# A change to a kernel

A Trainium2 kernel in Tile for eight cores. Each change is traced through the code before it is run; then its result is given, and at the end why.

## The inputs

From the reference program:

~~~python
kernel_name = 'mk_rec_standalone_d1_rec_r8_585824'
_drawn_inputs = setup_float32
def setup_float32(seed: int=0):
    np.random.seed(seed)
    _w = jnp.asarray
    def _rec_inputs():
        import jax
        import jax.numpy as jnp
        _rk = jax.random.key(0)
        r_x = -0.000154596 + 0.999967 * jax.random.normal(jax.random.fold_in(_rk, 1), (2048, 64, 128), jnp.float32)
        return r_x
    r_x = _rec_inputs()
    def _L0_rec_setup():
        import jax, jax.numpy as jnp
        import numpy as np
        B, F, E = (2048, 64, 128)
        ATT_D, HEADS = (32, 4)
        def _split_heads(t):
            b, f, _ = t.shape
            return t.reshape(b, f, HEADS, ATT_D).transpose(2, 0, 1, 3)
        key = jax.random.key(0)
        k0, k1, k2, k3, k4 = jax.random.split(key, 5)
        return {'x': jax.random.normal(k0, (B, F, E), dtype=jnp.float32), 'W_query': jax.random.normal(k1, (E, ATT_D * HEADS), dtype=jnp.float32) * 0.05, 'W_key': jax.random.normal(k2, (E, ATT_D * HEADS), dtype=jnp.float32) * 0.05, 'W_value': jax.random.normal(k3, (E, ATT_D * HEADS), dtype=jnp.float32) * 0.05, 'W_res': jax.random.normal(k4, (E, ATT_D * HEADS), dtype=jnp.float32) * 0.05}
    _L0_rec_all = _L0_rec_setup()
    _L0_rec_in = {k: v for k, v in _L0_rec_all.items() if k in ('W_query', 'W_key', 'W_value', 'W_res')}
    del _L0_rec_all
    return {'r_x': r_x, 'L0_rec_W_query': _L0_rec_in['W_query'], 'L0_rec_W_key': _L0_rec_in['W_key'], 'L0_rec_W_value': _L0_rec_in['W_value'], 'L0_rec_W_res': _L0_rec_in['W_res']}
def setup_float32(seed=0):
    import zlib
    import numpy as np
    out = dict(_drawn_inputs(seed))
    spreads = {}
    factors = {}
    for name, (base, spread) in spreads.items():
        noise = np.random.default_rng([zlib.crc32(name.encode()), seed]).standard_normal(out[name].shape)
        drawn = base * np.exp(spread * noise) if base else spread * noise
        out[name] = jnp.asarray(drawn.astype(out[name].dtype))
    for name, factor in factors.items():
        out[name] = (out[name] * factor).astype(out[name].dtype)
    return out
def setup_inputs():
    return {k: jnp.asarray(v).astype(jnp.bfloat16) for k, v in setup_float32(0).items()}
~~~

## The kernel

This version passes the check below.

~~~python
from concourse import bass, mybir
from concourse.libnrt import ArmIdentity
from concourse.kernels.custom_comms.operand import get_peer_info
from concourse.masks import make_identity
BF = mybir.dt.bfloat16
F32 = mybir.dt.float32
ACT = mybir.ActivationFunctionType
ALU = mybir.AluOpType
ENG = mybir.EngineType
NG = 16
NU = 2 * NG
CH = [[u] for u in range(NU)]
NC = len(CH)
CHUNK_OF = {u: c for c, us in enumerate(CH) for u in us}
S = 16
XPRE = 8
XLAG = 4
CRED = S // 2
XREM = 12
NF = 4
PAIR = 32
NCR = (NC - S) // CRED
CRED_AT = {12: (0, (1, 2, 3, 4)), 14: (0, (5, 6, 7)), 18: (1, (1, 2, 3, 4)), 20: (1, (5, 6, 7))}
_pa = {}
def peer(a, b):
    if not _pa:
        for k in range(128):
            arm = ArmIdentity(k, n=128)
            _pa[arm.logical] = arm.pa
    return get_peer_info(_pa[a], _pa[b])
def near_of(base):
    runs = [[], []]
    for r in range(1, 8):
        k = 0 if bin(peer(base + r, base).peer_dma_mask).count("1") == 16 else 1
        if runs[k] and runs[k][-1][1] == r:
            runs[k][-1][1] = r + 1
        else:
            runs[k].append([r, r + 1])
    return runs
def lanes(base, runs):
    return sum(bin(peer(base + r, base).peer_dma_mask).count("1") for a, b in runs for r in range(a, b))
def x_sender(base, g):
    near = [r for a, b in near_of(base)[0] for r in range(a, b)] or list(range(1, 8))
    return near[(g - XREM) % len(near)]
ORDER = """
W.4 T.0.0 W.1 TE.0.A T.1.1 Q.0.2 TEa.1.D K.0.3 TEb.1.D QE.0.A V.0.0 KE.0.A QM1.0 QYa.1.1 QYb.1.1 QM0.0 VE.0.A
T.2.2 S.0 QBa.1.A TE.2.D VB.0 QBb.1.A Ka.1.3 EX.0 Kb.1.3 V.1.0 KEa.1.D QXa.1.1 KEb.1.D QXb.1.1 K.2.2 QAa.1.D
VE.1.A AV.0 QAb.1.D KE.2.A Sa.1 VB.1 F0.0 Sb.1 EXa.1 R.0.3 F1a.0 Q.2.0 F1b.0 EXb.1 V.2.1 F2a.0 QE.2.A AVa.1
F2b.0 T.3.2 F3a.0 VE.2.A AVb.1 F3b.0 QM1.2 R.1.3 TE.3.A QM0.2 T.4.0 VB.2 F0.1 S.2 F1a.1 TE.4.A K.3.1 F1b.1
EX.2 Q.3.2 F2a.1 QY.4.0 F2b.1 F3a.1 QE.3.A F3b.1 AV.2 KE.3.A R.2.3 QM1.3 V.3.2 F0.2 QB.4.A QM0.3 K.4.1 F1a.2
VE.3.A S.3 F1b.2 KE.4.A T.5.0 F2a.2 VB.3 V.4.2 F2b.2 EX.3 QX.4.1 F3a.2 F3b.2 T.6.3 VE.4.D QA.4.A AV.3 TE.5.A
VB.4 R.3.2 F0.3 S.4 TE.6.A F1a.3 Q.5.1 F1b.3 EX.4 K.5.0 F2a.3 V.5.3 F2b.3 QE.5.A F3a.3 F3b.3 AV.4 KE.5.A R.4.2
QM1.5 Q.6.1 F0.4 VE.5.A QM0.5 K.6.0 F1a.4 QE.6.A S.5 VB.5 F1b.4 KE.6.A T.7.3 F2a.4 V.6.1 F2b.4 EX.5 R.5.0
F3a.4 F3b.4 T.8.2 QM1.6 QM0.6 TE.7.A AV.5 VE.6.D TE.8.A S.6 F0.5 Q.7.3 VB.6 F1a.5 EX.6 K.7.1 F1b.5 V.7.2 F2a.5
QE.7.A F2b.5 AV.6 F3a.5 KE.7.A F3b.5 R.6.0 QM1.7 Q.8.3 VE.7.A F0.6 QM0.7 K.8.1 F1a.6 QE.8.A S.7 VB.7 F1b.6
KE.8.A T.9.2 F2a.6 V.8.3 F2b.6 EX.7 R.7.1 F3a.6 F3b.6 T.10.0 QM1.8 QM0.8 TE.9.A AV.7 VE.8.D TE.10.A S.8 F0.7
Q.9.2 VB.8 F1a.7 EX.8 K.9.3 F1b.7 V.9.0 F2a.7 QE.9.A F2b.7 AV.8 F3a.7 KE.9.A F3b.7 R.8.1 QM1.9 VE.9.A Q.10.2
F0.8 QM0.9 K.10.3 F1a.8 QE.10.A S.9 VB.9 F1b.8 KE.10.A T.11.0 F2a.8 V.10.2 F2b.8 EX.9 R.9.3 F3a.8 F3b.8 T.12.1
QM1.10 QM0.10 TE.11.A AV.9 VE.10.D TE.12.A S.10 F0.9 Q.11.0 VB.10 F1a.9 EX.10 K.11.2 F1b.9 V.11.1 F2a.9
QE.11.A F2b.9 AV.10 F3a.9 KE.11.A F3b.9 Q.12.3 QM1.11 VE.11.A F0.10 R.10.0 QM0.11 K.12.2 F1a.10 QE.12.A S.11
VB.11 F1b.10 KE.12.A T.13.1 F2a.10 V.12.3 EX.11 F2b.10 R.11.2 F3a.10 F3b.10 T.14.0 QM1.12 QM0.12 TE.13.A AV.11
VE.12.D TE.14.A S.12 F0.11 Q.13.1 VB.12 EX.12 F1a.11 K.13.3 F1b.11 V.13.0 F2a.11 QE.13.A F2b.11 AV.12 F3a.11
KE.13.A F3b.11 R.12.2 QM1.13 VE.13.A Q.14.1 F0.12 QM0.13 K.14.3 F1.12 QE.14.A S.13 VB.13 KE.14.A T.15.0 F2.12
V.14.1 EX.13 R.13.3 QM1.14 T.16.2 F3.12 QM0.14 TE.15.A VE.14.D AV.13 TE.16.A S.14 F0.13 Q.15.0 VB.14 F1.13
EX.14 K.15.1 V.15.2 F2.13 QE.15.A AV.14 F3.13 KE.15.A R.14.3 QM1.15 Q.16.0 F0.14 VE.15.A QM0.15 K.16.1 F1.14
QE.16.A S.15 VB.15 KE.16.A T.17.2 F2.14 V.16.0 EX.15 R.15.1 QM1.16 T.18.3 F3.14 QM0.16 TE.17.A VE.16.D AV.15
TE.18.A S.16 F0.15 Q.17.2 VB.16 F1.15 EX.16 K.17.0 V.17.3 F2.15 QE.17.A AV.16 F3.15 KE.17.A R.16.1 QM1.17
Q.18.2 F0.16 VE.17.A QM0.17 K.18.0 F1.16 QE.18.A S.17 VB.17 KE.18.A T.19.3 F2.16 V.18.2 EX.17 R.17.0 QM1.18
T.20.1 F3.16 QM0.18 TE.19.A VE.18.D AV.17 TE.20.A S.18 F0.17 Q.19.3 VB.18 F1.17 EX.18 K.19.2 V.19.1 F2.17
QE.19.A AV.18 F3.17 KE.19.A R.18.0 QM1.19 Q.20.3 F0.18 VE.19.A QM0.19 K.20.2 F1.18 QE.20.A S.19 VB.19 KE.20.A
T.21.1 F2.18 V.20.3 EX.19 R.19.2 QM1.20 T.22.0 F3.18 QM0.20 TE.21.A VE.20.D AV.19 TE.22.A S.20 F0.19 Q.21.1
VB.20 F1.19 EX.20 K.21.3 V.21.0 F2.19 QE.21.A AV.20 F3.19 KE.21.A R.20.2 QM1.21 Q.22.1 F0.20 VE.21.A QM0.21
K.22.3 F1.20 QE.22.A S.21 VB.21 KE.22.A T.23.0 F2.20 V.22.1 EX.21 R.21.3 QM1.22 T.24.2 F3.20 QM0.22 TE.23.A
VE.22.D AV.21 TE.24.A S.22 F0.21 Q.23.0 VB.22 F1.21 EX.22 K.23.1 V.23.2 F2.21 QE.23.A AV.22 F3.21 KE.23.A
R.22.3 QM1.23 Q.24.0 F0.22 VE.23.A QM0.23 K.24.1 F1.22 QE.24.A S.23 VB.23 KE.24.A T.25.2 F2.22 V.24.0 EX.23
R.23.1 QM1.24 T.26.3 F3.22 QM0.24 TE.25.A VE.24.D AV.23 TE.26.A S.24 F0.23 Q.25.2 VB.24 F1.23 EX.24 K.25.0
V.25.3 F2.23 QE.25.A AV.24 F3.23 KE.25.A R.24.1 QM1.25 Q.26.2 F0.24 VE.25.A QM0.25 K.26.0 F1.24 QE.26.A S.25
VB.25 KE.26.A T.27.3 F2.24 V.26.2 EX.25 R.25.0 QM1.26 T.28.1 F3.24 QM0.26 TE.27.A VE.26.D AV.25 TE.28.A S.26
F0.25 Q.27.3 VB.26 F1.25 EX.26 K.27.2 V.27.1 F2.25 QE.27.A AV.26 F3.25 KE.27.A R.26.0 QM1.27 Q.28.3 F0.26
VE.27.A QM0.27 K.28.2 F1.26 QE.28.A S.27 VB.27 KE.28.A T.29.1 F2.26 V.28.3 EX.27 R.27.2 QM1.28 T.30.0 F3.26
QM0.28 TE.29.A VE.28.D AV.27 TE.30.A S.28 F0.27 Q.29.1 VB.28 F1.27 EX.28 K.29.3 V.29.0 F2.27 QE.29.A AV.28
F3.27 KE.29.A R.28.2 QM1.29 Q.30.1 F0.28 VE.29.A QM0.29 K.30.3 F1.28 QE.30.A S.29 VB.29 KE.30.A T.31.0 F2.28
V.30.1 EX.29 R.29.3 QM1.30 R.30.2 F3.28 QM0.30 TE.31.A VE.30.D AV.29 S.30 F0.29 Q.31.0 VB.30 F1.29 EX.30
K.31.1 F2.29 QE.31.A AV.30 F3.29 KE.31.A V.31.3 QM1.31 R.31.0 F0.30 VE.31.A QM0.31 F1.30 S.31 VB.31 F2.30
EX.31 F3.30 AV.31 F0.31 F1.31 F2.31 F3.31
""".split()
HALVED = {int(t.split(".")[1]) for t in ORDER if t.startswith("F3a")}
KEYS = [(c, hf, k) for c in range(NF) for hf in range(2) for k in range(2)]
KEYS += [(c, hf) for c in HALVED if c >= NF for hf in range(2)]
KEYS += [c for c in range(NF, S) if c not in HALVED]
def input_shard_spec():
    return {}
def kernel(tc, ins, outs):
    nc = tc.nc
    x, out = ins["r_x"], outs[0]
    ws = [ins["L0_rec_W_" + n] for n in ("query", "key", "value", "res")]
    xf = x.rearrange("(r g b) f e -> r g (b f) e", r=8, g=NG)
    of = out.rearrange("(r g b) f e -> r g (b f) e", r=8, g=NG)
    with (
        tc.sbuf_pool(name="recv", bufs=1) as rp,
        tc.sbuf_pool(name="const", bufs=1) as cp,
        tc.sbuf_pool(name="xin", bufs=XREM) as xp,
        tc.sbuf_pool(name="work", bufs=2) as wp,
        tc.psum_pool(name="mm", bufs=1) as mmp,
        tc.psum_pool(name="sp", bufs=1) as spp,
        tc.psum_pool(name="op", bufs=1) as opp,
    ):
        recv = rp.tile([128, 7, S, 512], BF, name="recv")
        w = cp.tile([128, 4, 128], BF, name="w")
        xs = [xp.tile([128, 8, 128], BF, name="xs") for _ in range(XREM)]
        xs += [rp.tile([128, 8, 128], BF, name=f"xr{g}") for g in range(XREM, NG)]
        def load(rank, g, sl=slice(0, 4), after=None):
            d = nc.sync.dma_start(xs[g][:].rearrange("p (m t) e -> p m (t e)", t=2)[:, sl],
                              xf[rank, g].rearrange("(m p two) e -> p m (two e)", m=4, two=2)[:, sl])
            if after is not None:
                tc.add_manual_dep(d.ins, after.ins.name, mybir.DependencyInfo(mybir.DependencyClass.Sync, mybir.DependencyReason.DATA),
                                  reason="pace the loads")
        for arm in tc.SwitchCoreId([ENG.SP], n=128):
            rank = arm.logical % 8
            load(rank, 0, slice(0, 2))
            load(rank, 0, slice(2, 4))
            for i in range(3):
                nc.sync.dma_start(w[:, i, :], ws[i][:, :])
            load(rank, 1)
            nc.sync.dma_start(w[:, 3, :], ws[3][:, :])
            load(rank, 2)
        for arm in tc.SwitchCoreId([ENG.SP], n=128):
            rank = arm.logical % 8
            for g in range(3, XREM if rank == 0 else XPRE):
                load(rank, g)
        zero = cp.tile([128, 512], BF, name="zero")
        nc.vector.memset(zero[:], 0.0)
        ident = cp.tile([128, 128], BF, name="ident")
        make_identity(nc, ident[:])
        mask = cp.tile([128, 2], F32, name="mask")
        nc.vector.memset(mask[:], 0.0)
        for h in range(4):
            nc.vector.memset(mask[32 * h : 32 * h + 32, h % 2 : h % 2 + 1], 1.0)
        wq2 = cp.tile([128, 2, 2, 2, 32], BF, name="wq2")
        nc.vector.memset(wq2[:], 0.0)
        for h2 in range(2):
            nc.vector.tensor_copy(wq2[:, h2, :, h2, :], w[:, 0, :].rearrange("p (a h d) -> p a h d", a=2, h=2)[:, :, h2, :])
        vbds = []
        for i in range(3):
            vb = cp.tile([128, 2, 16, 33], BF, name=f"vbd{i}")
            nc.gpsimd.memset(vb[:], 0.0)
            nc.gpsimd.memset(vb[0:64, 0, :, 32:33], 1.0)
            nc.gpsimd.memset(vb[64:128, 1, :, 32:33], 1.0)
            vbds.append(vb)
        r_all = cp.tile([128, NU, 2, 8], F32, name="r_all")
        okf = cp.tile([128, 8], F32, name="okf")
        nc.vector.memset(okf[:], 1.0)
        okv = cp.tile([128, 1], F32, name="okv")
        ones = cp.tile([128, 1], BF, name="ones")
        nc.vector.memset(ones[:], 1.0)
        xts, qs, ks, vs, es, os_, rps, sps, vps, ops, t1s, xps, pace, q0s, qps, kps = ({} for _ in range(16))
        def copy(eng, dst, src):
            (nc.vector.tensor_copy if eng == "D" else nc.scalar.copy)(dst, src)
        def own(table, key, make, hf):
            if hf != 1:
                table[key] = make()
            return table[key]
        def cols(hf, n):
            return slice(0, n) if hf is None else slice(hf * n // 2, (hf + 1) * n // 2)
        def T(i, slot=0, hf=None):
            xp_ = own(xps, i, lambda: mmp.tile([128, 4, 128], BF, name="xtp", tag=f"m{slot}"), hf)
            c = cols(hf, 128)
            for s in range(4):
                nc.tensor.transpose(xp_[:, s, c], xs[i // 2][c, 4 * (i % 2) + s, :], ident[c, c])
        def TE(i, eng="A", hf=None):
            xt = own(xts, i, lambda: wp.tile([128, 2, 128, 2], BF, name="xt", bufs=8), hf)
            c = cols(hf, 128)
            copy(eng, xt[:].rearrange("p m c t -> p m t c")[:, :, :, c], xps[i][:].rearrange("p (m t) c -> p m t c", t=2)[:, :, :, c])
        def project(table, key, name, slot, lhsT, i, hf):
            ps = own(table, key, lambda: mmp.tile([128, 512], F32, name=name, tag=f"m{slot}"), hf)
            c = cols(hf, 256)
            nc.tensor.matmul(ps[:].rearrange("p (m c) -> p m c", m=2)[:, :, c], lhsT,
                             xts[i][:].rearrange("p m c t -> p m (c t)")[:, :, c], start=True, stop=True)
        def part(ap, hf):
            return ap.rearrange("p (m c) -> p m c", m=2)[:, :, cols(hf, 256)]
        def Q(i, slot=1):
            project(qps, i, "psq", slot, w[:, 0, :], i, None)
        def QE(i, eng="A"):
            q0s[i] = wp.tile([128, 512], BF, name="q0", bufs=3)
            copy(eng, q0s[i][:], qps[i][:])
        def q_half(i, h2):
            if i not in qs or qs[i] is None:
                qs[i] = wp.tile([128, 2, 2, 4, 64], BF, name="q", bufs=4)
            return qs[i][:, h2].rearrange("p m c q -> p (m c q)")
        def QX(i, slot, hf=None, h2=0):
            project(qps, (i, h2), "psq", slot, wq2[:, h2].rearrange("p a h d -> p (a h d)"), i, hf)
        def QY(i, slot, hf=None):
            QX(i, slot, hf, 1)
        def QA(i, eng, hf=None, h2=0):
            copy(eng, part(q_half(i, h2), hf), part(qps[i, h2][:], hf))
        def QB(i, eng, hf=None):
            QA(i, eng, hf, 1)
        def QM0(i):
            nc.vector.tensor_scalar(q_half(i, 0), q0s[i][:], mask[:, 0:1], None, op0=ALU.mult)
        def QM1(i):
            nc.vector.tensor_scalar(q_half(i, 1), q0s[i][:], mask[:, 1:2], None, op0=ALU.mult)
        def K(i, slot=2, hf=None):
            project(kps, i, "psk", slot, w[:, 1, :], i, hf)
        def KE(i, eng="A", hf=None):
            k = own(ks, i, lambda: wp.tile([128, 2, 4, 64], BF, name="k", bufs=4), hf)
            copy(eng, part(k[:].rearrange("p m c q -> p (m c q)"), hf), part(kps[i][:], hf))
        def V(i, slot=0):
            vps[i] = mmp.tile([128, 512], F32, name="psv", tag=f"m{slot}")
            for c in range(4):
                for b in range(2):
                    nc.tensor.matmul(vps[i][64 * b : 64 * b + 64, c * 128 : (c + 1) * 128],
                                     xts[i][:, b, c * 32 : (c + 1) * 32, :].rearrange("p j t -> p (j t)"),
                                     w[:, 2, :], start=True, stop=True)
        def VE(i, eng="D"):
            vs[i] = wp.tile([128, 16, 32], BF, name="v", bufs=3)
            copy(eng, vs[i][:].rearrange("p a d -> p (a d)"), vps[i][:])
        def VB(i, j=None):
            vb = vbds[i % 3 if j is None else j]
            nc.gpsimd.tensor_copy(vb[0:64, 0, :, 0:32], vs[i][0:64])
            nc.gpsimd.tensor_copy(vb[64:128, 1, :, 0:32], vs[i][64:128])
        def VL(i):
            nc.gpsimd.tensor_copy(vbds[i % 3][0:64, 0, :, 0:32], vs[i][0:64])
        def VH(i, eng="D"):
            copy(eng, vbds[i % 3][64:128, 1, :, 0:32], vs[i][64:128])
        def S_(i, hf=None):
            sp_ = own(sps, i, lambda: spp.tile([128, 2, 512], F32, name="sp"), hf)
            q, k = qs[i], ks[i]
            for c in range(4)[cols(hf, 4)]:
                for b in range(2):
                    for hp in range(2):
                        rows = slice(64 * hp, 64 * hp + 64)
                        nc.tensor.matmul(
                            sp_[64 * b : 64 * b + 64, hp, c * 128 : c * 128 + 128],
                            k[rows, b, c, :],
                            q[rows, :, b, c, :].rearrange("p h (j t) -> p h t j", t=2),
                            start=True, stop=True)
        def EX(i, hf=None):
            e = own(es, i, lambda: wp.tile([128, 2, 4, 2, 2, 32], BF, name="e", bufs=3), hf)
            c = cols(hf, 512)
            nc.scalar.activation(e[:].rearrange("p a c h t j -> p a (c h t j)")[:, :, c], sps[i][:, :, c], ACT.Exp)
        def R(i, slot=3):
            rps[i] = mmp.tile([128, 2, 2, 128], F32, name="psr", tag=f"m{slot}")
            for b in range(2):
                for t in range(2):
                    nc.tensor.matmul(rps[i][:, t, b, :], xts[i][:, b, :, t], w[:, 3, :], start=True, stop=True)
        def AV(i, hf=None):
            op = own(ops, i, lambda: opp.tile([128, 2, 512], F32, name="op"), hf)
            opv = op[:, :, 0:264].rearrange("p t (b h d) -> p t b h d", b=2, h=4)
            e, vb = es[i], vbds[i % 3]
            for t in range(2):
                for h in range(4):
                    for c in range(4)[cols(hf, 4)]:
                        nc.tensor.matmul(
                            opv[32 * c : 32 * c + 32, t, :, h, :],
                            e[:, h // 2, c, h % 2, t, :],
                            vb[:, :, c * 4 + h, :],
                            start=True, stop=True, tile_position=(0, 32 * c))
        def o_of(i):
            return ops[i][:, :, 0:264].rearrange("p t (a d) -> p t a d", d=33)
        def F0(i):
            nc.vector.reciprocal(r_all[:, i], o_of(i)[:, :, :, 32])
        def F1(i, hf=None):
            t1 = own(t1s, i, lambda: wp.tile([128, 2, 8, 32], F32, name="t1"), hf)
            a = cols(hf, 8)
            shape = [128, 2, a.stop - a.start, 32]
            nc.vector.tensor_tensor(t1[:, :, a, :], o_of(i)[:, :, a, 0:32], r_all[:, i, :, a].unsqueeze(3).broadcast_to(shape), op=ALU.mult)
        def F2(i, hf=None):
            o = own(os_, i, lambda: wp.tile([128, 2, 2, 128], BF, name="o1", bufs=6), hf)
            b = cols(hf, 2)
            nc.vector.tensor_tensor(
                o[:, b].rearrange("p b t c -> p t b c"),
                t1s[i][:].rearrange("p t (b h) d -> p t b (h d)", b=2)[:, :, b],
                rps[i][:, :, b], op=ALU.add)
        def F3(i, hf=None):
            of_ = os_[i][:, cols(hf, 2)].rearrange("p m t c -> p (m t c)")
            pace[i] = nc.vector.tensor_scalar(of_, of_, 0.0, None, op0=ALU.max)
        def W(n):
            warm = opp.tile([128, 2, 512], F32, name="op")
            for _ in range(n):
                nc.tensor.matmul(warm[:, 0, :], zero[:, 0:128], zero[:], start=True, stop=True)
        def exact_unit(xst, u, dst_ap):
            xtp = mmp.tile([128, 4, 128], BF, name="xtp", tag="m0")
            for s in range(4):
                nc.tensor.transpose(xtp[:, s, :], xst[:, 4 * u + s, :], ident[:])
            xt = wp.tile([128, 2, 128, 2], BF, name="xt", bufs=8)
            nc.vector.tensor_copy(xt[:].rearrange("p m c t -> p m t c"), xtp[:].rearrange("p (m t) c -> p m t c", t=2))
            xts["x"] = xt
            qs["x"] = None
            Q("x")
            QE("x")
            QM0("x")
            QM1("x")
            K("x")
            KE("x")
            q, k, vb = qs["x"], ks["x"], vbds[u]
            ps = mmp.tile([128, 512], F32, name="psv", tag="m0")
            for c in range(4):
                for b in range(2):
                    nc.tensor.matmul(ps[64 * b : 64 * b + 64, c * 128 : (c + 1) * 128],
                                     xt[:, b, c * 32 : (c + 1) * 32, :].rearrange("p j t -> p (j t)"),
                                     w[:, 2, :], start=True, stop=True)
            v = wp.tile([128, 16, 32], BF, name="v", bufs=3)
            nc.vector.tensor_copy(v[:].rearrange("p a d -> p (a d)"), ps[:])
            nc.gpsimd.tensor_copy(vb[0:64, 0, :, 0:32], v[0:64])
            nc.gpsimd.tensor_copy(vb[64:128, 1, :, 0:32], v[64:128])
            sq = spp.tile([128, 2, 512], F32, name="sp")
            for c in range(4):
                for b in range(2):
                    for h2 in range(2):
                        for hp in range(2):
                            rows = slice(64 * hp, 64 * hp + 64)
                            c0 = c * 128 + h2 * 64
                            nc.tensor.matmul(sq[64 * b : 64 * b + 64, hp, c0 : c0 + 64], q[rows, h2, b, c, :], k[rows, b, c, :],
                                             start=True, stop=True)
            mx = wp.tile([128, 16], F32, name="mx", bufs=1)
            sqv = sq[:].rearrange("p a (n k) -> p (a n) k", k=64)
            nc.vector.tensor_reduce(mx[:], sqv, axis=mybir.AxisListType.X, op=ALU.max)
            sh = wp.tile([128, 16, 64], F32, name="sh", bufs=1)
            nc.vector.tensor_tensor(sh[:], sqv, mx[:].unsqueeze(2).broadcast_to([128, 16, 64]), op=ALU.subtract)
            pr = wp.tile([128, 16, 64], BF, name="pr", bufs=1)
            nc.scalar.activation(pr[:], sh[:], ACT.Exp)
            pt = spp.tile([128, 2, 512], F32, name="sp")
            for n in range(16):
                for b in range(2):
                    nc.tensor.matmul(pt[64 * b : 64 * b + 64, n // 8, (n % 8) * 64 : (n % 8) * 64 + 64], pr[:, n, :],
                                     ident[:, 64 * b : 64 * b + 64], start=True, stop=True)
            e = wp.tile([128, 2, 4, 2, 32, 2], BF, name="e", bufs=3)
            nc.scalar.copy(e[:].rearrange("p a c h j t -> p (a c h j t)"), pt[:].rearrange("p h c -> p (h c)"))
            R("x")
            op = opp.tile([128, 2, 512], F32, name="op")
            opv = op[:, :, 0:264].rearrange("p t (b h d) -> p t b h d", b=2, h=4)
            for t in range(2):
                for h in range(4):
                    for c in range(4):
                        nc.tensor.matmul(opv[32 * c : 32 * c + 32, t, :, h, :], e[:, h // 2, c, h % 2, :, t],
                                         vb[:, :, c * 4 + h, :], start=True, stop=True, tile_position=(0, 32 * c))
            op8 = op[:, :, 0:264].rearrange("p t (a d) -> p t a d", d=33)
            rz = wp.tile([128, 2, 8], F32, name="rz", bufs=1)
            nc.vector.reciprocal(rz[:], op8[:, :, :, 32])
            t1 = wp.tile([128, 2, 8, 32], F32, name="t1")
            nc.vector.tensor_tensor(t1[:], op8[:, :, :, 0:32], rz[:].unsqueeze(3).broadcast_to([128, 2, 8, 32]), op=ALU.mult)
            o = wp.tile([128, 2, 2, 128], BF, name="o1", bufs=6)
            nc.vector.tensor_tensor(o[:].rearrange("p b t c -> p t b c"),
                                    t1[:].rearrange("p t (b h) d -> p t b (h d)", b=2), rps["x"][:], op=ALU.add)
            of_ = o[:].rearrange("p m t c -> p (m t c)")
            nc.vector.tensor_scalar(of_, of_, 0.0, None, op0=ALU.max)
            nc.sync.dma_start(dst_ap[:, 2 * u : 2 * u + 2], o[:].rearrange("p m t c -> p m (t c)"))
        def credit(cc, credits, base, k, ranks):
            for r in ranks:
                p = peer(base, base + r)
                cc.remote_sem_update(credits[k], pid=p.peer_pid, routing_id=p.peer_routing_id,
                                     dma_engine_mask=p.peer_dma_mask & -p.peer_dma_mask,
                                     release=[recv[:, r - 1, CRED * k % S : CRED * k % S + CRED, :]])
        def store(a, b, ci, m0, m1, src):
            for m in range(m0, m1):
                nc.sync.dma_start(of[a:b, ci // 2].rearrange("r (m p two) e -> m p r (two e)", m=4, two=2)[m],
                                  src[:, :, 256 * (m - m0) : 256 * (m - m0) + 256])
        def send(cc, credits, ci, hf):
            o = os_[ci]
            f = cols(hf, 512)
            m = cols(hf, 2)
            m0 = 2 * (ci % 2)
            gx = (ci + 1) // 2 + XLAG
            last = hf != 0
            for arm in tc.SwitchCoreId([ENG.Pool, ENG.SP], n=128):
                rank = arm.logical % 8
                base = arm.logical - rank
                if rank == 0:
                    def own_store(m):
                        nc.sync.dma_start(
                            of[0, ci // 2].rearrange("(m p two) e -> p m (two e)", m=4, two=2)[:, m0 + m.start : m0 + m.stop],
                            o[:, m].rearrange("p m t c -> p m (t c)"))
                    if hf is None or ci == 0:
                        own_store(m)
                    elif hf == 1:
                        own_store(slice(0, 2))
                    near, far = near_of(base)
                    if ci < NF:
                        for k, runs in enumerate((near, far)):
                            if runs:
                                cc.wait_inc(sem_of[ci, hf, k], lanes(base, runs), acquire=[recv[:, a - 1 : b - 1, ci % S, f] for a, b in runs])
                            for a, b in runs:
                                store(a, b, ci, m0 + m.start, m0 + m.stop, recv[:, a - 1 : b - 1, ci % S, f])
                    elif hf is not None:
                        cc.wait_inc(sem_of[ci, hf], lanes(base, [[1, 8]]), acquire=[recv[:, :, ci % S, f]])
                        store(1, 8, ci, m0 + hf, m0 + hf + 1, recv[:, :, ci % S, f])
                    elif ci < PAIR or ci % 2:
                        n = 1 if ci < PAIR else 2
                        s0 = (ci - n + 1) % S
                        cc.wait_inc(sem_of[ci], n * lanes(base, [[1, 8]]), acquire=[recv[:, :, s0 : s0 + n, :]])
                        for j in range(n):
                            store(1, 8, ci, m0 - 2 * (n - 1 - j), m0 - 2 * (n - 1 - j) + 2, recv[:, :, s0 + j, :])
                    if last and ci % 2 == 1 and XREM <= gx - 1 < NG:
                        cc.wait_inc(xsems[gx - 1 - XREM], lanes(base, [[x_sender(base, gx - 1), x_sender(base, gx - 1) + 1]]),
                                    acquire=[xs[gx - 1][:]])
                    if last and ci in CRED_AT:
                        credit(cc, credits, base, *CRED_AT[ci])
                else:
                    p = peer(arm.logical, base)
                    if ci >= S and ci % CRED == 0 and hf != 1:
                        cc.wait_inc(credits[(ci - S) // CRED], 1, block_collective=True)
                    if last and ci % 2 == 0 and ci // 2 + XPRE < XREM:
                        load(rank, ci // 2 + XPRE, after=pace[ci])
                    if last and ci % 2 == 0 and XREM <= gx + 1 and gx < NG:
                        if gx >= XREM and rank == x_sender(base, gx):
                            cc.remote_dma(xs[gx][:].rearrange("p m e -> p (m e)"), xs[gx][:].rearrange("p m e -> p (m e)"),
                                          remote_sem=xsems[gx - XREM], pid=p.peer_pid, routing_id=p.peer_routing_id,
                                          dma_engine_mask=p.peer_dma_mask)
                        if gx >= XREM:
                            load(rank, gx, after=pace[ci])
                        if XREM <= gx + 1 < NG and rank == x_sender(base, gx + 1):
                            load(0, gx + 1, after=pace[ci])
                    is_far = int(bin(p.peer_dma_mask).count("1") != 16)
                    cc.remote_dma(recv[:, rank - 1, ci % S, f], o[:, m].rearrange("p m t c -> p (m t c)"),
                                  remote_sem=sem_of[ci, hf, is_far] if ci < NF else sem_of[ci] if hf is None else sem_of[ci, hf],
                                  pid=p.peer_pid, routing_id=p.peer_routing_id, dma_engine_mask=p.peer_dma_mask)
        with tc.collective(replica_groups=[list(range(8))], shared_outs=[recv[:], okf[:]] + [t[:] for t in xs[XREM:]],
                           sems=len(KEYS) + NCR) as cc:
            free = list(cc.sems)
            sem_of = {c: free.pop() for c in KEYS}
            for ci in range(S, NC):
                c = ci - S
                sem_of[ci] = sem_of[(c, 1, 1) if c < NF else (c, 1) if c in HALVED else c]
            credits = [free.pop() for _ in range(NCR)]
            oksem = sem_of[0, 0, 1]
            xsems = [sem_of[1, 0, 0], sem_of[2, 0, 0], sem_of[3, 0, 0], sem_of[4, 0]][: NG - XREM]
            with tc.manual_schedule(engines={ENG.PE, ENG.Activation, ENG.DVE, ENG.Pool}):
                fns = dict(VL=VL, VH=VH, QX=QX, QY=QY, T=T, TE=TE, Q=Q, QE=QE, QA=QA, QB=QB, QM0=QM0, QM1=QM1, K=K, KE=KE, V=V, VE=VE, VB=VB, S=S_, EX=EX,
                           R=R, AV=AV, F0=F0, F1=F1, F2=F2, F3=F3, W=W)
                for f in ("T", "TE", "QX", "QY", "QA", "QB", "K", "KE", "S", "EX", "AV", "F1", "F2", "F3"):
                    for hf in range(2):
                        fns[f + "ab"[hf]] = lambda *a, fn=fns[f], hf=hf: fn(*a, hf=hf)
                for step in ORDER:
                    f, i, *arg = step.split(".")
                    fns[f](int(i), *arg)
                    if f[:2] == "F3":
                        send(cc, credits, int(i), {"": None, "a": 0, "b": 1}[f[2:]])
                rf = r_all[:].rearrange("p u t a -> p (u t a)")
                lo = wp.tile([128, NU * 16], F32, name="lo", bufs=1)
                nc.vector.tensor_scalar(lo[:], rf, 1e-24, None, op0=ALU.is_gt)
                nc.vector.scalar_tensor_tensor(lo[:], rf, 1e24, lo[:], op0=ALU.is_lt, op1=ALU.mult)
                nc.vector.tensor_reduce(okv[:], lo[:], axis=mybir.AxisListType.X, op=ALU.min)
            for arm in tc.SwitchCoreId([ENG.Pool, ENG.SP], n=128):
                rank = arm.logical % 8
                base = arm.logical - rank
                if rank == 0:
                    tot = sum(bin(peer(base + r, base).peer_dma_mask).count("1") for r in range(1, 8))
                    cc.wait_inc(oksem, tot, acquire=[okf[:]])
                else:
                    p = peer(arm.logical, base)
                    cc.remote_dma(okf[:, rank : rank + 1], okv[:], remote_sem=oksem, pid=p.peer_pid,
                                  routing_id=p.peer_routing_id, dma_engine_mask=p.peer_dma_mask)
        okb = cp.tile([128, 1], BF, name="okb")
        okm = cp.tile([128, 1], F32, name="okm")
        nc.vector.tensor_reduce(okm[:], okf[:], axis=mybir.AxisListType.X, op=ALU.min)
        nc.vector.tensor_tensor(okb[:], okm[:], okv[:], op=ALU.mult)
        okp = mmp.tile([1, 1], F32, name="okp", tag="m1")
        nc.tensor.matmul(okp[:], okb[:], ones[:], start=True, stop=True)
        oki = cp.tile([1, 1], mybir.dt.int32, name="oki")
        nc.vector.tensor_copy(oki[:], okp[:])
        okr = nc.values_load(oki[0:1, 0:1], min_val=0, max_val=128)
        with tc.If(okr < 128):
            xg = x.rearrange("(g b) f e -> g (b f) e", b=16)
            og = out.rearrange("(g b) f e -> g (b f) e", b=16)
            with tc.For_i(0, 8 * NG, 1) as gi:
                xst = xp.tile([128, 8, 128], BF, name="xs")
                nc.sync.dma_start(xst[:].rearrange("p (m t) e -> p m (t e)", t=2),
                                  xg[bass.ds(gi, 1)].rearrange("o (m p two) e -> p (o m) (two e)", m=4, two=2))
                for u in range(2):
                    exact_unit(xst, u, og[bass.ds(gi, 1)].rearrange("o (m p two) e -> p (o m) (two e)", m=4, two=2))
~~~

## The check

Each version is built for the chip and then run in the instruction-level simulator with its race detector on. The run must end, and the outputs must be finite and agree with the reference within bounds. A version can fail by a data race, a semaphore race, a deadlock, NaN or inf, wrong values, a read of memory that it has not written, or a refusal by the build. The simulator fills memory that was never written with NaN and refuses most reads of bytes that still belong to an earlier tile. Tile gives a tile its slot at its first write; tiles of one tag take their slots in the order in which the code first writes them, while other ready work may be reordered; a deadlock over slots is found when the kernel is built.

## Change 1, to the kernel above

~~~diff
--- before.py
+++ after.py
@@ -16,7 +16,7 @@
 XPRE = 8
 XLAG = 4
 CRED = S // 2
-XREM = 12
+XREM = 11
 NF = 4
 PAIR = 32
 NCR = (NC - S) // CRED
@@ -399,8 +399,8 @@
                     p = peer(arm.logical, base)
                     if ci >= S and ci % CRED == 0 and hf != 1:
                         cc.wait_inc(credits[(ci - S) // CRED], 1, block_collective=True)
-                    if last and ci % 2 == 0 and ci // 2 + XPRE < XREM:
-                        load(rank, ci // 2 + XPRE, after=pace[ci])
+                    if last and ci % 2 == 0 and XPRE <= ci // 2 + XPRE - 3 < XREM:
+                        load(rank, ci // 2 + XPRE - 3, after=pace[ci])
                     if last and ci % 2 == 0 and XREM <= gx + 1 and gx < NG:
                         if gx >= XREM and rank == x_sender(base, gx):
                             cc.remote_dma(xs[gx][:].rearrange("p m e -> p (m e)"), xs[gx][:].rearrange("p m e -> p (m e)"),
@@ -423,7 +423,7 @@
                 sem_of[ci] = sem_of[(c, 1, 1) if c < NF else (c, 1) if c in HALVED else c]
             credits = [free.pop() for _ in range(NCR)]
             oksem = sem_of[0, 0, 1]
-            xsems = [sem_of[1, 0, 0], sem_of[2, 0, 0], sem_of[3, 0, 0], sem_of[4, 0]][: NG - XREM]
+            xsems = [sem_of[1, 0, 0], sem_of[2, 0, 0], sem_of[3, 0, 0], sem_of[4, 0], sem_of[5, 0]][: NG - XREM]
             with tc.manual_schedule(engines={ENG.PE, ENG.Activation, ENG.DVE, ENG.Pool}):
                 fns = dict(VL=VL, VH=VH, QX=QX, QY=QY, T=T, TE=TE, Q=Q, QE=QE, QA=QA, QB=QB, QM0=QM0, QM1=QM1, K=K, KE=KE, V=V, VE=VE, VB=VB, S=S_, EX=EX,
                            R=R, AV=AV, F0=F0, F1=F1, F2=F2, F3=F3, W=W)
~~~

### Trace

1. The diff, hunk by hunk.
 - `XREM = 11`: alters the `xin` pool's `bufs`, the split between `xs` and `xr{g}` tiles, `shared_outs`, `x_sender`, rank 0's initial loads, and the send and wait conditions for x.
 - The paced load: the group becomes `ci // 2 + XPRE - 3`, guarded by `XPRE <= ... < XREM`. It touches `xs[8..10]` and `pace`.
 - `xsems` gains `sem_of[5, 0]`, and the slice is now `[:5]`.

2. Tiles and space. `xs` is 11 pool tiles, plus `xr11..xr15` in `rp`. That is 16 tiles of 8*128*2 = 2048 bytes per partition, as before. `shared_outs` takes the five `xr` tiles. The fallback's `xs` tile reuses one of 11 slots after the main loop's readers. The space does not grow.

3. Is every group loaded on ranks 1 to 7? Groups 0..7 are loaded up front. The new guard gives ci=6 -> 8, ci=8 -> 9, ci=10 -> 10; at ci=4 the value is 7 and at ci=12 it is 11, both excluded. These three ci are in `HALVED`, so `last` holds only at `F3b`, after `pace[ci]` is set. Each load is emitted before its reader. For groups 11..15, `load(rank, gx)` runs at even ci=14..22, and `T.22` stands after `F3.17`. Closed.

4. Rank 0's groups. The up-front loop `range(3, XREM if rank == 0 else XPRE)` covers 3..10. For 11..15 the wait is at odd ci with gx-1 = (ci+1)//2+3: ci=15 -> 11, ci=17 -> 12, ci=23 -> 15. `T.22` comes after `F3.15`, `T.30` after `F3.23`. The acquire names `xs[gx - 1]`, so every read is preceded by its wait.

5. Does the sender hold rank 0's block before sending? At ci=12, gx=10: `load(0, gx + 1, after=pace[ci])` fills `xs[11]`. At ci=14, gx=11: the remote DMA leaves from `xs[11]`, then `load(rank, 11)` overwrites it. That is the same two-step spacing for every group, and the accesses are to one tile, tracked by Tile. Nothing found.

6. Do the semaphore names exist? `F3a.4` and `F3a.5` put 4 and 5 in `HALVED`, so keys (4,0) and (5,0) exist. Reuse for ci>=16 takes (c,1,1) or (c,1), never (5,0); `oksem` is (0,0,1). No collision of names. The mapping is now g=11 -> (1,0,0), 12 -> (2,0,0), 13 -> (3,0,0), 14 -> (4,0), 15 -> (5,0).

7. Each of these semaphores has an earlier use. Is the x increment ordered after that earlier wait? For g=15 the send is at ci=22. The sender passed `cc.wait_inc(credits[(ci - S) // CRED], 1, block_collective=True)` at ci=16, and rank 0 issues credit 0 at ci=12 or 14, behind its waits for ci<=5. For g=12 the send is at ci=16, and the credit wait stands above it in the same arm. Both are ordered.

8. For g=11 the send is at ci=14. The guard `ci >= S` is false there, so the sender has taken no credit. Its credit may have been sent at rank 0's ci=12, but nothing waits for it until ci=16. No other printed line before ci=14 makes a nonzero rank wait for rank 0's progress through the chunks.

9. Consequence. Rank 0 at ci=1, hf=0 waits on `sem_of[1, 0, 0]` for `lanes(base, near)`. `x_sender(base, 11)` is near[0] when the near list is not empty. Suppose it runs ahead to ci=14 while another near rank has not sent its ci=1 half. Its 16 new increments can then stand in for the missing ones, and rank 0 stores stale `recv`. The later wait at ci=15 can likewise be met by the late ci=1 increments, releasing `xs[11]` early. With XREM=12 the first x send was at ci=16, so this crossing was closed by the credit.

10. Does the order of sends from one rank close it? The sender's own (1,0,0) send precedes its x send, but the count sums several ranks, so the other ranks remain unordered. The suspicion stands.

11. Weighing. Loads, space and names hold. The fault is the reuse of (1,0,0) at ci=14 without a credit: a wait that different increments can meet, present in the ordering whatever the timing. Stale data would follow only on some schedules. The forecast is that the race detector reports a semaphore race on `sem_of[1, 0, 0]`.

Verdict before the run: it fails with a semaphore race (chance of passing: 6 in 100).

### Result

The version failed with a semaphore race.

~~~text
concourse.bass_interp.WorkerRaceCondition: Worker process crashed during simulation: 1 (exit code 1)
Worker 1 raised bass_rust.SemaphoreRace: core 1 (I-8169) increments semaphore 134:collective_33_88 from 48 to 64 and is ordered neither after SP (I-52717)'s wait for it >= 48 nor after core 3 (I-2562) (incremented it to 16), core 1 (I-2560) (incremented it to 32), core 2 (I-2561) (incremented it to 48), which that wait counted: on hardware it may land first and be what that wait saw instead.
~~~

## Trying a fix

Steps 8 and 9 found it: core 1's I-8169 is the uncredited send of group 11, and 48 on semaphore 134 is the near ranks' first half of chunk 1. The repair puts group 11 on `sem_of[15]`, counted in one wait with chunk 15, so no earlier count exists.

~~~diff
--- before.py
+++ after.py
@@ -388,8 +388,10 @@
                         n = 1 if ci < PAIR else 2
                         s0 = (ci - n + 1) % S
-                        cc.wait_inc(sem_of[ci], n * lanes(base, [[1, 8]]), acquire=[recv[:, :, s0 : s0 + n, :]])
+                        xr = [[x_sender(base, XREM), x_sender(base, XREM) + 1]] if ci == S - 1 else []
+                        cc.wait_inc(sem_of[ci], n * lanes(base, [[1, 8]]) + lanes(base, xr),
+                                    acquire=[recv[:, :, s0 : s0 + n, :]] + [xs[XREM][:] for _ in xr])
                         for j in range(n):
                             store(1, 8, ci, m0 - 2 * (n - 1 - j), m0 - 2 * (n - 1 - j) + 2, recv[:, :, s0 + j, :])
-                    if last and ci % 2 == 1 and XREM <= gx - 1 < NG:
+                    if last and ci % 2 == 1 and XREM < gx - 1 < NG:
                         cc.wait_inc(xsems[gx - 1 - XREM], lanes(base, [[x_sender(base, gx - 1), x_sender(base, gx - 1) + 1]]),
                                     acquire=[xs[gx - 1][:]])
@@ -424,5 +426,5 @@
             credits = [free.pop() for _ in range(NCR)]
             oksem = sem_of[0, 0, 1]
-            xsems = [sem_of[1, 0, 0], sem_of[2, 0, 0], sem_of[3, 0, 0], sem_of[4, 0], sem_of[5, 0]][: NG - XREM]
+            xsems = [sem_of[S - 1], sem_of[1, 0, 0], sem_of[2, 0, 0], sem_of[3, 0, 0], sem_of[4, 0]][: NG - XREM]
             with tc.manual_schedule(engines={ENG.PE, ENG.Activation, ENG.DVE, ENG.Pool}):
                 fns = dict(VL=VL, VH=VH, QX=QX, QY=QY, T=T, TE=TE, Q=Q, QE=QE, QA=QA, QB=QB, QM0=QM0, QM1=QM1, K=K, KE=KE, V=V, VE=VE, VB=VB, S=S_, EX=EX,
~~~

Group 11 and chunk 15 share one wait for all their increments, so none is uncounted. The next use of that semaphore is chunk 31, behind the credit taken at ci=24. Groups 12 to 15 go out behind the first credit. `T.22` now also waits for every rank's chunk 15, which needs nothing later from rank 0. No semaphore is added. The remaining risk is a fault in the early remote write of `xs[11]` that the first race hid. Chance of passing: 86 in 100.

The patched version passed the check.

The run confirms that the race is gone and that no fault hidden by it shows in the simulator; the patched version was not run on a chip. The patch cures the fault but adds more order than needed: on rank 0, `T.22` waits for all chunk 15 blocks, and their stores for group 11. The joint wait at `ci == S - 1` and the `xsems` list are written for `XREM = 11`; for another `XREM` the slots and the waits must be worked out again.

## Why change 1 failed

The rule, from the message: an increment must be ordered after the earlier wait it could satisfy, or after the increments that wait counted. Before the change, group 12 went out at ci=16, behind a credit whose `release=` covers `recv` slots 0 to 7.

On a chip harm is possible (not run): SP could store stale `recv`. The DMA page of the Trainium skill reports stale reads when two in-flight DMAs share one semaphore. It needs core 1 to run about twelve units ahead of a near peer.

The trace in hindsight. Steps 8 and 9 decided it.

Step 6 is false in "Reuse for ci>=16 takes (c,1,1) or (c,1)": ci=28 to 31 give c=12 to 15, outside `HALVED`, and take plain `sem_of[c]`. (5,0) is still untouched. The patched version uses such a slot, `sem_of[15]`, whose next use is at ci=31, behind the second credit.

Step 7 reaches a true order, but "behind its waits for ci<=5" is not the reason for it: an ordinary `cc.wait_inc` itself holds no engine; later accesses to its `acquire=` buffers wait. The order comes from `release=` on `recv` slots 0 to 7, which waits for the stores out of them.

Step 9 is false where the wait at ci=15 releases `xs[11]` early: counts add up on a slot, so that wait needs 64, which takes all four increments, the x block's own included.

To carry over. When a change moves a send that reuses a semaphore to an earlier step, check that its increment is still ordered after the semaphore's earlier wait, or after the increments which that wait counted. A blocking credit taken before the send, whose release covers the reads behind the earlier wait, is one way to get that order; a slot whose first wait counts the increment, as in the patch, needs none.
